# A change to a kernel

A Trainium2 kernel in raw Bass. Each change is traced through the code before it is run; then its result is given, and at the end why.

## The inputs

The reference program's inputs, by name, type and shape:

~~~text
L0_attn_x: float32 [1, 2048, 128]
L0_attn_phazor_init_re: float32 [128]
L0_attn_phazor_init_im: float32 [128]
L0_attn_phazor_angle: float32 [128]
L0_attn_ln_minus_ln_phazor_abs: float32 [128]
L0_attn_last_conv_re: float32 [128]
L0_attn_last_conv_im: float32 [128]
L0_attn_ln_phazor_scale: float32 [128]
L0_ffn_W_r: float32 [128, 128]
L0_ffn_W_k: float32 [128, 128]
L0_ffn_W_v: float32 [128, 128]
L0_ffn_mu_r: float32 [128]
L0_ffn_mu_k: float32 [128]
L1_attn_norm_g: float32 [128]
L1_attn_norm_b: float32 [128]
L1_attn_f_Win: float32 [512, 128]
L1_attn_f_convw: float32 [256, 1, 4]
L1_attn_f_convb: float32 [256]
L1_attn_f_Wx: float32 [40, 256]
L1_attn_f_Wdt: float32 [256, 8]
L1_attn_f_bdt: float32 [256]
L1_attn_f_Alog: float32 [256, 16]
L1_attn_f_D: float32 [256]
L1_attn_f_Wout: float32 [128, 256]
L1_attn_b_Win: float32 [512, 128]
L1_attn_b_convw: float32 [256, 1, 4]
L1_attn_b_convb: float32 [256]
L1_attn_b_Wx: float32 [40, 256]
L1_attn_b_Wdt: float32 [256, 8]
L1_attn_b_bdt: float32 [256]
L1_attn_b_Alog: float32 [256, 16]
L1_attn_b_D: float32 [256]
L1_attn_b_Wout: float32 [128, 256]
L1_ffn_ln1_g: float32 [128]
L1_ffn_ln1_b: float32 [128]
L1_ffn_ln2_g: float32 [128]
L1_ffn_ln2_b: float32 [128]
L1_ffn_wq: float32 [128, 128]
L1_ffn_bq: float32 [128]
L1_ffn_wk: float32 [128, 128]
L1_ffn_bk: float32 [128]
L1_ffn_wv: float32 [128, 128]
L1_ffn_bv: float32 [128]
L1_ffn_wo: float32 [128, 128]
L1_ffn_bo: float32 [128]
L1_ffn_gate_w: float32 [128, 8]
L1_ffn_gate_b: float32 [8]
L1_ffn_w1: float32 [8, 128, 512]
L1_ffn_b1: float32 [8, 512]
L1_ffn_w2: float32 [8, 512, 128]
L1_ffn_b2: float32 [8, 128]
~~~

## The kernel

This version passes the check below. Parts that the changes do not touch are left out, as marked.

~~~python
from contextlib import ExitStack
import numpy as np
import concourse.bass as bass
from concourse import mybir
F32 = mybir.dt.float32
BF16 = mybir.dt.bfloat16
I32 = mybir.dt.int32
ALU = mybir.AluOpType
ACT = mybir.ActivationFunctionType
AX = mybir.AxisListType
P = 128
T = 2048
NT = T // P
CH = 512
NCH = T // CH
TPC = CH // P
EPS = 1e-5
TWO_PI = 2 * np.pi
SIN_SCALE = 6.283185
ROUND = 12582912.0
NH, HD = 16, 8
NE, NF = 8, 512
NFB = NF // P
DI, NS, KC, DR = 256, 16, 4, 8
NB = DI // P
VECS = ["init_re", "init_im", "angle", "lnml", "lc_re", "lc_im", "ln_scale", "mu_r", "mu_k",
# ... lines 27 to 34 stand in the diff
    def enter_sem(self, nc, name):
        handle = nc.alloc_semaphore(name=name)
        self.sems.append(handle)
        return handle
    def end_stage(self, nc):
        nc.clear_and_free_semaphores(self.sems)
        nc.all_engine_barrier()
        self.sems = []
def natural(dram):
    return dram.rearrange("o (i p) d -> p (o i) d", p=P)
def layer0_stage(nc, S, dr):
    with ExitStack() as ctx:
        def sb(name, shape, dt=F32):
            return ctx.enter_context(nc.sbuf_tensor(name, shape, dt))
        def sem(name):
            return S.enter_sem(nc, name)
        X = sb("l0_x", [P, NT, P])
        XN = sb("l0_xn", [P, NT, P])
# ... lines 53 to 74 left out
        W = sb("l0_w", [P, 3, P])
        sc = sb("l0_sc", [P, 16])
        (decay, dec_s, r_abs, gate, freq, a_re, a_im, na_im, l_re, l_im, tmp1, tmp2, in_re, in_im, tmp3,
         _) = [sc[:, i:i + 1] for i in range(16)]
        ident_w = S.ident
        banks = S.banks
        x_in = [sem(f"l0_x_in{q}") for q in range(4)]
        vec_in, w_in = sem("l0_vec_in"), sem("l0_w_in")
        pool_c, dve_c, act_c = sem("l0_pool_chain"), sem("l0_dve_chain"), sem("l0_act_chain")
        ident_ready = sem("l0_ident_ready")
        tok_ready = sem("l0_tok_ready")
        decay_ready, decs_ready, rabs_ready = sem("l0_decay"), sem("l0_decs"), sem("l0_rabs")
# ... lines 87 to 94 left out
        block = ctx.enter_context(nc.Block())
        def V(name):
            return S.vec[:, VCOL[name]:VCOL[name] + 1]
        @block.sync
        def _(sp):
            sp.dma_start(S.vec[:, :], dr["vecs"]).then_inc(vec_in, 16)
            for q in range(4):
                sp.dma_start(X[:, 4 * q:4 * q + 4, :], natural(dr["x"])[:, 4 * q:4 * q + 4, :]).then_inc(x_in[q], 16)
            sp.dma_start(W[:, :, :], dr["w_mix"].rearrange("m c d -> c m d")).then_inc(w_in, 16)
            sp.wait_ge(w_in, 16)
        @block.gpsimd
        def _(pool):
# ... lines 107 to 111 left out
            pool.affine_select(out=S.ident[:, :], in_=S.ident[:, :], compare_op=ALU.not_equal, fill=1.0,
                               base=0, pattern=[[-1, P]], channel_multiplier=1).then_inc(ident_ready, 1)
# ... lines 114 to 159 left out
            def link(ins):
                count[0] += 1
                ins.then_inc(dve_c, 1)
                dve.wait_ge(dve_c, count[0])
# ... lines 164 to 303 left out
DM = DQ + 3
VW = 32
def attention_prep_stage(nc, S, dr):
    with ExitStack() as ctx:
        def sb(name, shape, dt=F32):
            return ctx.enter_context(nc.sbuf_tensor(name, shape, dt))
        def sem(name):
            return S.enter_sem(nc, name)
        W = sb("ap_w", [P, 3, P])
        bv = sb("ap_bv", [P, P])
        hn = sb("ap_hn", [P, T])
        rem = sb("ap_rem", [P, T])
        parts = sb("ap_parts", [P, 3, T], BF16)
        banks = S.banks
        w_in, dve_c = sem("ap_w_in"), sem("ap_dve_chain")
        ones_ready, ones_in = sem("ap_ones_ready"), sem("ap_ones_in")
        hn_ready, qk_psum, v_psum = sem("ap_hn"), sem("ap_qk_psum"), sem("ap_v_psum")
        f_ready, hi_ready, v_ready = sem("ap_f"), sem("ap_hi"), sem("ap_v")
        rem1_ready, parts_ready = sem("ap_rem1"), sem("ap_parts_ready")
        stored = [sem("ap_stored_q"), sem("ap_stored_k")]
        block = ctx.enter_context(nc.Block())
        def V(name):
            return S.vec[:, VCOL[name]:VCOL[name] + 1]
# ... lines 327 to 341 left out
        def _(pool):
            pool.memset(S.ones[:, :], 1.0).then_inc(ones_ready, 1)
        @block.scalar
        def _(act):
            for w, bias in enumerate(("bq", "bk")):
                if w:
                    act.wait_ge(parts_ready, w)
                    act.wait_ge(stored[0], 16)
                for c in range(NCH):
                    act.wait_ge(qk_psum, NCH * w + c + 1)
                    act.activation(rem[:, c * CH:(c + 1) * CH], banks[4 * w + c][:, :], ACT.Identity,
                                   bias=V(bias)).then_inc(f_ready, 1)
                act.wait_ge(f_ready, NCH * (w + 1))
                act.activation(parts[:, 0, :], rem[:, :], ACT.Copy).then_inc(hi_ready, 1)
# ... lines 356 to 358 left out
            def link(ins):
                count[0] += 1
                ins.then_inc(dve_c, 1)
                dve.wait_ge(dve_c, count[0])
# ... lines 363 to 391 left out
def attention_stage(nc, S, dr):
    with ExitStack() as ctx:
        def sb(name, shape, dt=F32):
            return ctx.enter_context(nc.sbuf_tensor(name, shape, dt))
        def sem(name):
            return S.enter_sem(nc, name)
# ... lines 398 to 414 left out
        o_bank, ring = S.banks[4], S.banks[5:8]
        loaded = [[sem(f"at_loaded{g}{jp}") for jp in range(HG // 2)] for g in range(NG)]
        mrow_in = sem("at_mrow_in")
        ring_full, ring_free = sem("at_ring_full"), sem("at_ring_free")
        neg_ready, split, m3_ready = sem("at_neg"), sem("at_split"), sem("at_m3")
# ... lines 420 to 422 left out
        block = ctx.enter_context(nc.Block())
# ... lines 424 to 669 left out
def attention_out_stage(nc, S, dr):
    with ExitStack() as ctx:
        def sb(name, shape, dt=F32):
            return ctx.enter_context(nc.sbuf_tensor(name, shape, dt))
        def sem(name):
            return S.enter_sem(nc, name)
        W = sb("ao_w", [P, P])
# ... lines 677 to 679 left out
        w_in, oT_psum, oT_ready, proj_done, dve_c = (sem("ao_w_in"), sem("ao_oT_psum"), sem("ao_oT_ready"),
                                                     sem("ao_proj"), sem("ao_dve_chain"))
        nat_ready = sem("ao_nat_ready")
        banks = S.banks
        block = ctx.enter_context(nc.Block())
        @block.sync
        def _(sp):
            sp.dma_start(W[:, :], dr["wo"]).then_inc(w_in, 16)
            sp.dma_start(bo[:, :], dr["bo"]).then_inc(w_in, 16)
            sp.wait_ge(w_in, 32)
        @block.scalar
        def _(act):
            for c in range(NCH):
                act.wait_ge(oT_psum, c + 1)
                act.activation(oT[:, c * CH:(c + 1) * CH], banks[c][:, :], ACT.Copy).then_inc(oT_ready, 1)
        @block.tensor
        def _(pe):
            for c in range(NCH):
                pe.wait_ge(nat_ready, c + 1)
                for i in range(TPC):
                    mm = pe.transpose(banks[c][:, P * i:P * (i + 1)], nat[:, TPC * c + i, :], S.ident[:, :])
                mm.then_inc(oT_psum, 1)
            pe.wait_ge(w_in, 32)
            for c in range(NCH):
                pe.wait_ge(oT_ready, c + 1)
                for i in range(TPC):
                    t = TPC * c + i
                    mm = pe.matmul(banks[4 + c][:, P * i:P * (i + 1)], oT[:, P * t:P * (t + 1)], W[:, :],
                                   start=True, stop=True)
                mm.then_inc(proj_done, 1)
        @block.vector
        def _(dve):
            for c in range(NCH):
                tiles = slice(TPC * c, TPC * (c + 1))
                dve.tensor_copy(nat[:, tiles, :].rearrange("p i (g d) -> p g i d", g=NG),
                                S.v[:, :, tiles, :]).then_inc(nat_ready, 1)
            dve.wait_ge(w_in, 32)
            for c in range(NCH):
# ... lines 718 to 720 left out
                dve.tensor_tensor(x2, x2, banks[4 + c][:, :].rearrange("p (i d) -> p i d", d=P), ALU.add).then_inc(dve_c, 1)
                dve.wait_ge(dve_c, 3 * c + 1)
                dve.tensor_tensor(x2, x2, bo[:, :].unsqueeze(1).to_broadcast([P, TPC, P]), ALU.add).then_inc(dve_c, 1)
                dve.wait_ge(dve_c, 3 * c + 2)
                dve.tensor_tensor(r, r, x2, ALU.add).then_inc(dve_c, 1)
def attention(nc, S, dr):
    with ExitStack() as ctx:
        S.qk_dram = [nc.dram_tensor(f"{n}_parts", [3, P, T], BF16).ap() for n in "qk"]
        S.v = ctx.enter_context(nc.sbuf_tensor("at_v", [P, NG, NT, HG * HD], F32))[:, :, :, :]
        S.identb = ctx.enter_context(nc.sbuf_tensor("identb", [P, P], BF16))
        with ExitStack() as big:
            S.qs = big.enter_context(nc.sbuf_tensor("at_qs", [P, 2, HG * T], BF16))
            S.ks = big.enter_context(nc.sbuf_tensor("at_ks", [P, 2, HG * T], BF16))
            S.qm = big.enter_context(nc.sbuf_tensor("at_qm", [P, 2, HG // 2 * T], BF16))
            S.km = big.enter_context(nc.sbuf_tensor("at_km", [P, 2, HG // 2 * T], BF16))
            with ExitStack() as c2:
                S.ones = c2.enter_context(nc.sbuf_tensor("at_ones", [3, T], BF16))
                attention_prep_stage(nc, S, dr)
                S.end_stage(nc)
            attention_stage(nc, S, dr)
            S.end_stage(nc)
# ... lines 742 to 748 stand in the diff
        def sb(n, shape, dt=F32):
            return ctx.enter_context(nc.sbuf_tensor(f"mp{name}_{n}", shape, dt))
# ... lines 751 to 889 stand in the diff
        def sb(n, shape, dt=F32):
# ... lines 891 to 981 stand in the diff
    with ExitStack() as ctx:
        def sem(n):
            return S.enter_sem(nc, f"mo{name}_{n}")
        w_out = ctx.enter_context(nc.sbuf_tensor(f"mo{name}_w", [P, NB, P], F32))
        nat = ctx.enter_context(nc.sbuf_tensor(f"mo{name}_nat", [P, NCH, CH], F32))
        w_load, out_psum, nat_ready, turned, added = sem("w_load"), sem("psum"), sem("nat_ready"), sem("turned"), sem("added")
        banks = S.banks
        block = ctx.enter_context(nc.Block())
        @block.sync
        def _(sp):
            sp.dma_start(w_out[:, :, :], dr["w_out"][d].rearrange("(b p) e -> p b e", p=P)).then_inc(w_load, 16)
            sp.wait_ge(w_load, 16)
        @block.tensor
        def _(pe):
            pe.wait_ge(w_load, 16)
            for c in range(NCH):
                for i in range(TPC):
                    t = TPC * c + i
                    for b in range(NB):
                        mm = pe.matmul(banks[c][:, P * i:P * (i + 1)], S.zs[:, b, P * t:P * (t + 1)], w_out[:, b, :],
                                       start=(b == 0), stop=(b == NB - 1))
                mm.then_inc(out_psum, 1)
# ... lines 1004 to 1008 left out
        def _(act):
            if d:
                for c in range(NCH):
                    act.wait_ge(out_psum, c + 1)
                    act.activation(nat[:, c, :], banks[c], ACT.Copy).then_inc(nat_ready, 1)
        @block.vector
        def _(dve):
            for c in range(NCH):
                if d == 0:
                    dve.wait_ge(out_psum, c + 1)
                    r = S.res[:, TPC * c:TPC * (c + 1), :]
                    dve.tensor_tensor(r, r, banks[c].rearrange("p (i d) -> p i d", d=P), ALU.add).then_inc(added, 1)
                else:
                    dve.wait_ge(turned, c + 1)
                    for i in range(TPC):
                        r = S.res[:, NT - 1 - (TPC * c + i), :]
                        dve.tensor_tensor(r, r, banks[4 + c][:, P * i:P * (i + 1)], ALU.add).then_inc(added, 1)
def mamba(nc, S, dr):
# ... lines 1027 to 1044 stand in the diff
    with ExitStack() as ctx:
        def sb(n, shape, dt=F32):
            return ctx.enter_context(nc.sbuf_tensor(f"xp_{n}", shape, dt))
        def sem(n):
            return S.enter_sem(nc, f"xp_{n}")
        st6, mv = sb("st6", [P, NT, 6]), sb("mv", [P, NT, 2])
        lnv, rstd = sb("lnv", [P, NT]), sb("rstd", [P, NT])
        xn = sb("xn", [P, NT, P])
# ... lines 1053 to 1056 left out
        banks = S.banks
        w_load, rank_ready, dve_c, act_c = sem("w_load"), sem("rank"), sem("dve_chain"), sem("act_chain")
        var_ready, rstd_ready, xn_ready, xn_psum, hn_ready = sem("var"), sem("rstd"), sem("xn_r"), sem("xn_psum"), sem("hn_r")
        lg_psum, oh_ready, ohT_psum, ohT_ready, b2_psum = sem("lg_psum"), sem("oh_r"), sem("ohT_psum"), sem("ohT_r"), sem("b2_psum")
        block = ctx.enter_context(nc.Block())
        def V(n):
            return S.vec[:, VCOL[n]:VCOL[n] + 1]
        @block.sync
        def _(sp):
            sp.dma_start(gw[:, :], dr["gate_w"]).then_inc(w_load, 16)
            sp.dma_start(gb[:, :], dr["gate_b"]).then_inc(w_load, 16)
            sp.dma_start(b2[:, :], dr["b2"]).then_inc(w_load, 16)
            sp.wait_ge(w_load, 48)
        @block.gpsimd
        def _(pool):
            pool.iota(rank_i[:, :], pattern=[[-1, NE]], base=NE, channel_multiplier=0).then_inc(rank_ready, 1)
        @block.scalar
        def _(act):
            act.wait_ge(var_ready, 1)
            act.activation(lnv[:, :], lnv[:, :], ACT.Ln).then_inc(act_c, 1)
            act.wait_ge(act_c, 1)
            act.activation(rstd[:, :], lnv[:, :], ACT.Exp, scale=-0.5).then_inc(rstd_ready, 1)
            for c in range(NCH):
                act.wait_ge(xn_psum, c + 1)
                act.activation(S.hn2[:, c * CH:(c + 1) * CH], banks[c], ACT.Identity, bias=V("ln2_b"),
                               scale=V("ln2_g")).then_inc(hn_ready, 1)
            for c in range(NCH):
                act.wait_ge(ohT_psum, c + 1)
                act.activation(ohT[:, c * CH:(c + 1) * CH], banks[c][0:NE, :], ACT.Copy).then_inc(ohT_ready, 1)
        @block.vector
        def _(dve):
            count = [0]
            def link(ins):
                count[0] += 1
                ins.then_inc(dve_c, 1)
                dve.wait_ge(dve_c, count[0])
            for i in range(NT):
                last = dve.bn_stats(st6[:, i, :], S.xn1[:, i, :])
            link(last)
            for i in range(NT):
                last = dve.bn_aggr(mv[:, i, :], st6[:, i, :])
# ... lines 1098 to 1146 left out
def moe_stage(nc, S, dr):
    with ExitStack() as ctx:
        def sb(n, shape, dt=F32):
            return ctx.enter_context(nc.sbuf_tensor(f"xe_{n}", shape, dt))
        def sem(n):
            return S.enter_sem(nc, f"xe_{n}")
        w1, w2, b1 = sb("w1", [P, 2, NF]), sb("w2", [P, 2, NFB, P]), sb("b1", [P, 2, NFB])
        mid = sb("mid", [P, 2, NFB, CH])
        banks = S.banks
        w_load = [sem("w_load0"), sem("w_load1")]
        mid_psum, mid_ready, y_psum, added = sem("mid_psum"), sem("mid_ready"), sem("y_psum"), sem("added")
        block = ctx.enter_context(nc.Block())
# ... lines 1159 to 1173 left out
        def _(act):
            with act.Fori(0, NP) as ep:
                for par in range(2):
                    for c in range(NCH):
                        step = NCH * par + c
                        act.wait_ge(y_psum, ep * (2 * NCH) + (step + 1))
                        for f in range(NFB):
                            act.wait_ge(mid_psum, ep * (2 * NCH * NFB) + (NFB * step + f + 1))
                            act.activation(mid[:, c % 2, f, :], banks[f], ACT.Relu,
                                           bias=b1[:, par, f:f + 1]).then_inc(mid_ready, 1)
        @block.vector
        def _(dve):
            dve.sem_inc(added, 2)
            with dve.Fori(0, NP) as ep:
                for par in range(2):
                    for c in range(NCH):
                        step = NCH * par + c
                        dve.wait_ge(y_psum, ep * (2 * NCH) + (step + 3))
                        for i in range(TPC):
                            t = TPC * c + i
                            ins = dve.scalar_tensor_tensor(
# ... lines 1195 to 1200 left out
        def _(pe):
# ... lines 1202 to 1209 left out
            def output(ep, par, c):
# ... lines 1211 to 1213 left out
                for i in range(TPC):
                    for f in range(NFB):
                        mm = pe.matmul(banks[4 + c % 2][:, P * i:P * (i + 1)], mid[:, c % 2, f, P * i:P * (i + 1)],
                                       w2[:, par, f, :], start=(f == 0), stop=(f == NFB - 1))
                mm.then_inc(y_psum, 1)
            with pe.Fori(0, NP) as ep:
                for par in range(2):
                    for c in range(NCH):
                        if c == 0:
                            pe.wait_ge(w_load[par], ep * 48 + 48)
                        hidden(ep, par, c)
                        if par or c:
                            output(ep, *divmod(NCH * par + c - 1, NCH))
                output(ep, 1, NCH - 1)
def moe(nc, S, dr):
    with ExitStack() as ctx:
        S.hn2 = ctx.enter_context(nc.sbuf_tensor("x_hn2", [P, T], F32))
        S.oh = ctx.enter_context(nc.sbuf_tensor("x_oh", [P, NT, NE], F32))
        moe_prep_stage(nc, S, dr)
        S.end_stage(nc)
        moe_stage(nc, S, dr)
        S.end_stage(nc)
def build(nc, dr, out, upto=9):
    with ExitStack() as ctx:
        S = Shared()
        S.sems = []
        S.ident = ctx.enter_context(nc.sbuf_tensor("ident", [P, P], F32))
        S.flip = ctx.enter_context(nc.sbuf_tensor("flip", [P, P], F32))
        S.vec = ctx.enter_context(nc.sbuf_tensor("vec", [P, NV], F32))
        S.res = ctx.enter_context(nc.sbuf_tensor("res", [P, NT, P], F32))
        S.xn1 = ctx.enter_context(nc.sbuf_tensor("xn1", [P, NT, P], F32))
        S.xh = ctx.enter_context(nc.sbuf_tensor("xh", [P, 2, T], F32))
        psum = ctx.enter_context(nc.psum_tensor("psum", [P, 8 * CH], F32))
        S.psum = psum
        S.banks = [psum[:, i * CH:(i + 1) * CH] for i in range(8)]
        S.sc01, S.sc23 = psum[:, 0:2 * CH], psum[:, 2 * CH:4 * CH]
        layer0_stage(nc, S, dr)
        S.end_stage(nc)
# ... lines 1252 to 1255 left out
            def _(sp):
                sp.dma_start(natural(out), S.res[:, :, :]).then_inc(out_done, 16)
                sp.wait_ge(out_done, 16)
STAGES = [attention, mamba, moe]
def pack(inputs):
    a = {k: np.asarray(v) for k, v in inputs.items()}
    out = {"x": a["L0_attn_x"]}
    col = {"init_re": a["L0_attn_phazor_init_re"], "init_im": a["L0_attn_phazor_init_im"],
           "angle": a["L0_attn_phazor_angle"], "lnml": a["L0_attn_ln_minus_ln_phazor_abs"],
           "lc_re": a["L0_attn_last_conv_re"], "lc_im": a["L0_attn_last_conv_im"],
           "ln_scale": a["L0_attn_ln_phazor_scale"], "mu_r": a["L0_ffn_mu_r"], "mu_k": a["L0_ffn_mu_k"],
           "norm_g": a["L1_attn_norm_g"], "norm_b": a["L1_attn_norm_b"], "bq": a["L1_ffn_bq"], "bk": a["L1_ffn_bk"]}
    for n in ("ln1_g", "ln1_b", "ln2_g", "ln2_b"):
        col[n] = a[f"L1_ffn_{n}"]
    for d in "fb":
        for b in range(NB):
# ... lines 1272 to 1281 stand in the diff
    for n in ("wq", "wk", "wv", "wo", "gate_w"):
        out[n] = a[f"L1_ffn_{n}"]
# ... lines 1284 to 1298 stand in the diff
    from concourse.bass_utils import run_bass_kernel_spmd
    nc = bacc.Bacc("TRN2", target_bir_lowering=False, num_devices=1)
    arrays = pack(inputs)
    dr = {k: nc.dram_tensor(f"in_{k}", v.shape, mybir.dt.from_np(v.dtype), kind="ExternalInput").ap()
          for k, v in arrays.items()}
    out = nc.dram_tensor("out_0", (1, T, P), F32, kind="ExternalOutput").ap()
    build(nc, dr, out)
    r = run_bass_kernel_spmd(nc, [{f"in_{k}": v for k, v in arrays.items()}], core_ids=[0])
    return r.results[0]["out_0"]
~~~

## The check

Each version is built for the chip and then run in the instruction-level simulator with its race detector on. The run must end, and the outputs must be finite and agree with the reference within bounds. A version can fail by a data race, a semaphore race, a deadlock, NaN or inf, wrong values, a read of memory that it has not written, or a refusal by the build. The simulator fills memory that was never written with NaN and refuses most reads of bytes that still belong to an earlier tile. The race detector takes semaphore waits and drains, with what follows from them, as order. Queue order serves between TensorE's matmuls and transposes, except in the row-tile case below; on another engine it does not order a compute instruction's write after an earlier compute instruction's read, whatever the distance. It also counts as data races, when nothing orders them, two engines on one PSUM bank and 32-partition quadrant, reads included; two matmuls from different row tiles of one tiling mode into one bank and quadrant; and two Pool instructions in which different Q7 cores both read or both write the same 16 partitions, the cores being counted from each operand's start partition. A wait on an engine's compute instruction covers its earlier compute instructions. Most reads of SBUF or PSUM bytes last written under another tensor's name are refused, padding included.

## Change 1, to the kernel above

~~~diff
--- before.py
+++ after.py
@@ -27,8 +27,6 @@
         "norm_g", "norm_b", "ln1_g", "ln1_b", "ln2_g", "ln2_b", "bq", "bk"]
 for _d in "fb":
     VECS += [f"{_d}_{n}{b}" for n in ("convb", "bdt", "D") for b in range(NB)]
-    VECS += [f"{_d}_convw{b}{k}" for b in range(NB) for k in range(KC)]
-    VECS += [f"{_d}_Alog{b}_{s}" for b in range(NB) for s in range(NS)]
 VCOL = {n: i for i, n in enumerate(VECS)}
 NV = len(VECS)
 class Shared:
@@ -742,7 +740,11 @@
         attention_out_stage(nc, S, dr)
         S.end_stage(nc)
 BC = 2 * NS
-BC3 = 3 * BC
+GC = 32
+SP4 = P // GC
+NQ = NS // SP4
+NJ = P // GC
+NTILE = (DI // GC) * NQ
 def mamba_prep_stage(nc, S, dr, d):
     name = "fb"[d]
     with ExitStack() as ctx:
@@ -751,139 +753,150 @@
         def sem(n):
             return S.enter_sem(nc, f"mp{name}_{n}")
         w_in_sb = sb("w_in", [P, 2 * DI])
-        w_x = sb("w_x", [P, NB, BC3 + DR])
+        taps = sb("taps", [P, KC, DI])
+        w_x = sb("w_x", [P, NB, BC + DR])
         w_dt = sb("w_dt", [P, DI])
-        xm = sb("xm", [P, T])
-        up = sb("up", [P, NB, T + KC - 1])
-        rem = xm
-        soft = up
-        mid = sb("mid", [P, T], BF16)
-        dtr = sb("dtr", [P, T])
-        banks, lo4, hi4 = S.banks, S.psum[:, 0:T], S.psum[:, T:2 * T]
-        w_load = sem("w_load")
-        pad_ready, xm_ready, dve_c, act_c, pool_c = sem("pad"), sem("xm_r"), sem("dve_chain"), sem("act_chain"), sem("pool_chain")
-        u_psum, u_out, z_psum, z_out = sem("u_psum"), sem("u_out"), sem("z_psum"), sem("z_out")
-        conv_ready, u_ready = sem("conv"), sem("u_ready")
-        xd_psum, hi_ready, dtr_ready, split_done = sem("xd_psum"), sem("hi"), sem("dtr_r"), sem("split")
-        dt_psum, relu_ready, soft_ready, aexp_ready = sem("dt_psum"), sem("relu"), sem("soft"), sem("aexp")
-        exp_ready = sem("exp_ready")
+        xm = sb("xm", [P, KC - 1 + T])
+        bcx = sb("bcx", [BC + DR, T])
+        soft, dt, dtu = sb("soft", [P, NB, T]), sb("dt", [P, NB, T]), sb("dtu", [P, NB, T])
+        ring = S.banks
+        R = len(ring)
+        w_load, taps_in, alog_in = sem("w_load"), sem("taps_in"), sem("alog_in")
+        pad_ready, xm_ready, taps_ready, consts = sem("pad"), sem("xm_r"), sem("taps_r"), sem("consts")
+        ring_full, ring_free = sem("ring_full"), sem("ring_free")
+        exp_ready, ln_ready, dt_ready, dtu_ready = sem("exp_r"), sem("ln_r"), sem("dt_r"), sem("dtu_r")
+        bc_stored, dt_stored, dtu_stored = sem("bc_st"), sem("dt_st"), sem("dtu_st")
+        aexp_ready = sem("aexp")
         block = ctx.enter_context(nc.Block())
+        UZ = 2 * NB * NCH
+        ORDER = [("x", 0)]
+        for c in range(NCH):
+            if c + 1 < NCH:
+                ORDER.append(("x", c + 1))
+            ORDER += [("d", c, b) for b in range(NB)]
+        USE = {key: UZ + n for n, key in enumerate(ORDER)}
         def V(n):
             return S.vec[:, VCOL[n]:VCOL[n] + 1]
+        def cols(c):
+            return slice(c * CH, (c + 1) * CH)
         @block.sync
         def _(sp):
+            for k in range(KC):
+                sp.dma_start(taps[:, k, :], dr["taps"][d, k:k + 1, :].to_broadcast([P, DI])).then_inc(taps_in, 16)
             sp.dma_start(w_in_sb[:, :], dr["w_in"][d]).then_inc(w_load, 16)
             sp.dma_start(w_x[:, :, :], dr["w_x"][d].rearrange("(b p) e -> p b e", p=P)).then_inc(w_load, 16)
-            sp.dma_start(w_dt[BC3:BC3 + DR, :], dr["w_dt"][d]).then_inc(w_load, 16)
-            sp.wait_ge(w_load, 48)
+            sp.dma_start(w_dt[BC:BC + DR, :], dr["w_dt"][d]).then_inc(w_load, 16)
+            sp.dma_start(S.aneg[:, :], dr["alog"][d]).then_inc(alog_in, 16)
+            for c in range(NCH):
+                sp.wait_ge(ring_free, USE["x", c] + 1)
+                sp.dma_start(S.bc_dram[:, cols(c)], bcx[0:BC, cols(c)]).then_inc(bc_stored, 16)
+            for c in range(NCH):
+                sp.wait_ge(dt_ready, c + 1)
+                sp.dma_start(S.dt_dram.rearrange("(b p) t -> p b t", p=P)[:, :, cols(c)],
+                             dt[:, :, cols(c)]).then_inc(dt_stored, 16)
+                sp.wait_ge(dtu_ready, c + 1)
+                sp.dma_start(S.dtu_dram.rearrange("(b p) t -> p b t", p=P)[:, :, cols(c)],
+                             dtu[:, :, cols(c)]).then_inc(dtu_stored, 16)
+            sp.wait_ge(alog_in, 16)
+            sp.wait_ge(bc_stored, 16 * NCH)
+            sp.wait_ge(dt_stored, 16 * NCH)
+            sp.wait_ge(dtu_stored, 16 * NCH)
         @block.gpsimd
         def _(pool):
-            pool.memset(up[:, :, 0:KC - 1], 0.0).then_inc(pad_ready, 1)
-            if d == 0:
-                pool.memset(S.sel[:, :], 0.0).then_inc(pool_c, 1)
-                sel = S.sel[:, :].rearrange("k (j m) -> k j m", m=P)
-                for r in range(3):
-                    pool.wait_ge(pool_c, r + 1)
-                    pool.affine_select(out=sel, in_=sel, compare_op=ALU.not_equal, fill=1.0, base=-BC * r,
-                                       pattern=[[-1, BC], [0, P]], channel_multiplier=1).then_inc(pool_c, 1)
+            pool.memset(xm[:, 0:KC - 1], 0.0).then_inc(pad_ready, 1)
+            for c in range(NCH):
+                pool.wait_ge(dt_ready, c + 1)
+                pool.tensor_tensor(dtu[:, :, cols(c)], dt[:, :, cols(c)], S.u[:, :, cols(c)],
+                                   ALU.mult).then_inc(dtu_ready, 1)
         @block.scalar
         def _(act):
-            for b in range(NB):
-                act.wait_ge(u_psum, b + 1)
-                act.activation(up[:, b, KC - 1:KC - 1 + T], (lo4, hi4)[b], ACT.Copy).then_inc(u_out, 1)
-            for b in range(NB):
-                act.wait_ge(z_psum, b + 1)
-                act.activation(S.zs[:, b, :], (lo4, hi4)[b], ACT.Silu).then_inc(z_out, 1)
-            for b in range(NB):
-                act.wait_ge(conv_ready, b + 1)
-                act.activation(S.u[:, b, :], S.dt[:, b, :], ACT.Silu).then_inc(u_ready, 1)
-            act.wait_ge(xd_psum, 1)
-            act.activation(dtr[BC3:BC3 + DR, :], S.psum[BC3:BC3 + DR, 0:T], ACT.Copy).then_inc(dtr_ready, 1)
-            act.wait_ge(dtr_ready, 1)
-            act.activation(S.bc[:, :], S.psum[0:BC3, 0:T], ACT.Copy).then_inc(hi_ready, 1)
-            a0 = VCOL[f"{name}_Alog0_0"]
-            act.activation(S.aneg[:, :], S.vec[:, a0:a0 + NB * NS], ACT.Exp).then_inc(aexp_ready, 1)
-            for b in range(NB):
-                act.wait_ge(dt_psum, b + 1)
-                sf = soft[:, b, 0:T]
-                act.activation(sf, (hi4, lo4)[b], ACT.Abs, bias=V(f"{name}_bdt{b}")).then_inc(act_c, 1)
-            for b in range(NB):
-                sf = soft[:, b, 0:T]
-                act.wait_ge(act_c, b + 1)
-                act.activation(sf, sf, ACT.Exp, scale=-1.0).then_inc(exp_ready, 1)
-            for b in range(NB):
-                sf = soft[:, b, 0:T]
-                act.wait_ge(exp_ready, b + 1)
-                act.activation(sf, sf, ACT.Ln, bias=1.0).then_inc(soft_ready, 1)
+            use = 0
+            for c in range(NCH):
+                for b in range(NB):
+                    act.wait_ge(ring_full, use + 1)
+                    act.activation(S.u[:, b, cols(c)], ring[use % R], ACT.Silu, bias=V(f"{name}_convb{b}"))\
+                        .then_inc(ring_free, 1)
+                    use += 1
+                for b in range(NB):
+                    act.wait_ge(ring_full, use + 1)
+                    act.activation(S.zs[:, b, cols(c)], ring[use % R], ACT.Silu).then_inc(ring_free, 1)
+                    use += 1
+            act.wait_ge(alog_in, 16)
+            act.activation(S.aneg[:, :], S.aneg[:, :], ACT.Exp).then_inc(aexp_ready, 1)
+            for key in ORDER:
+                act.wait_ge(ring_full, use + 1)
+                if key[0] == "x":
+                    act.activation(bcx[:, cols(key[1])], ring[use % R][0:BC + DR, :], ACT.Copy).then_inc(ring_free, 1)
+                else:
+                    _, c, b = key
+                    act.activation(soft[:, b, cols(c)], ring[use % R], ACT.Abs, bias=V(f"{name}_bdt{b}"))
+                    act.activation(dt[:, b, cols(c)], ring[use % R], ACT.Relu, bias=V(f"{name}_bdt{b}"))\
+                        .then_inc(ring_free, 1)
+                    if b == NB - 1:
+                        act.wait_ge(ring_free, use + 1)
+                        act.activation(soft[:, :, cols(c)], soft[:, :, cols(c)], ACT.Exp, scale=-1.0).then_inc(exp_ready, 1)
+                use += 1
+            for c in range(NCH):
+                act.wait_ge(exp_ready, c + 1)
+                act.activation(soft[:, :, cols(c)], soft[:, :, cols(c)], ACT.Ln, bias=1.0).then_inc(ln_ready, 1)
         @block.vector
         def _(dve):
-            count = [0]
-            def link(ins):
-                count[0] += 1
-                ins.then_inc(dve_c, 1)
-                dve.wait_ge(dve_c, count[0])
-            dve.tensor_scalar(xm[:, :], S.xh[:, d, :], V("norm_g"), V("norm_b"), ALU.mult, ALU.add).then_inc(xm_ready, 1)
+            for c in range(NCH):
+                dve.tensor_scalar(xm[:, KC - 1 + c * CH:KC - 1 + (c + 1) * CH], S.xh[:, d, cols(c)], V("norm_g"), V("norm_b"),
+                                  ALU.mult, ALU.add).then_inc(xm_ready, 1)
+                if c == 0:
+                    dve.wait_ge(taps_in, 16 * KC)
+                    dve.wait_ge(w_load, 48)
+                    dve.tensor_tensor(taps[:, :, :], taps[:, :, :],
+                                      w_in_sb[:, 0:DI].unsqueeze(1).to_broadcast([P, KC, DI]), ALU.mult).then_inc(taps_ready, 1)
             for b in range(NB):
-                link(dve.tensor_scalar(S.diag[:, b, :], S.ident[:, :], V(f"{name}_D{b}"), None, ALU.mult))
-            dve.wait_ge(pad_ready, 1)
-            for b in range(NB):
-                dve.wait_ge(u_out, b + 1)
-                acc = S.dt[:, b, :]
-                link(dve.tensor_scalar(acc, up[:, b, 0:T], V(f"{name}_convw{b}0"), V(f"{name}_convb{b}"),
-                                       ALU.mult, ALU.add))
-                for k in range(1, KC):
-                    ins = dve.scalar_tensor_tensor(out=acc, in0=up[:, b, k:k + T], scalar=V(f"{name}_convw{b}{k}"),
-                                                   in1=acc, op0=ALU.mult, op1=ALU.add)
-                    if k < KC - 1:
-                        link(ins)
-                    else:
-                        ins.then_inc(conv_ready, 1)
-            dve.wait_ge(hi_ready, 1)
-            link(dve.tensor_tensor(rem[0:BC3, :], S.psum[0:BC3, 0:T], S.bc[:, :], ALU.subtract))
-            dve.tensor_copy(S.bc[BC:2 * BC, :], rem[BC:2 * BC, :])
-            link(dve.tensor_copy(mid[2 * BC:BC3, :], rem[2 * BC:BC3, :]))
-            dve.tensor_tensor(S.bc[2 * BC:BC3, :], rem[2 * BC:BC3, :], mid[2 * BC:BC3, :],
-                              ALU.subtract).then_inc(split_done, 1)
+                dve.tensor_scalar(S.diag[:, b, :], S.ident[:, :], V(f"{name}_D{b}"), None, ALU.mult).then_inc(consts, 1)
+            for s in range(SP4):
+                rows = slice(GC * s, GC * (s + 1))
+                dve.tensor_copy(S.stack[rows, :], S.ident[rows, rows]).then_inc(consts, 1)
             dve.wait_ge(aexp_ready, 1)
-            link(dve.tensor_scalar(S.aneg[:, :], S.aneg[:, :], -1.0, None, ALU.mult))
-            for b in range(NB):
-                dve.wait_ge(act_c, b + 1)
-                dve.tensor_scalar(S.dt[:, b, :], (hi4, lo4)[b], V(f"{name}_bdt{b}"), 0.0, ALU.add,
-                                  ALU.max).then_inc(relu_ready, 1)
-            for b in range(NB):
-                dve.wait_ge(relu_ready, b + 1)
-                dve.wait_ge(soft_ready, b + 1)
-                link(dve.tensor_tensor(S.dt[:, b, :], S.dt[:, b, :], soft[:, b, 0:T], ALU.add))
-                link(dve.tensor_tensor(S.dtu[:, b, :], S.dt[:, b, :], S.u[:, b, :], ALU.mult))
+            dve.tensor_scalar(S.aneg[:, :], S.aneg[:, :], -1.0, None, ALU.mult).then_inc(consts, 1)
+            for c in range(NCH):
+                dve.wait_ge(ring_free, USE["d", c, NB - 1] + 1)
+                dve.wait_ge(ln_ready, c + 1)
+                dve.tensor_tensor(dt[:, :, cols(c)], dt[:, :, cols(c)], soft[:, :, cols(c)], ALU.add).then_inc(dt_ready, 1)
         @block.tensor
         def _(pe):
+            use = 0
             pe.wait_ge(w_load, 48)
-            pe.wait_ge(xm_ready, 1)
-            for which, done, free in ((0, u_psum, None), (1, z_psum, u_out)):
+            pe.wait_ge(taps_ready, 1)
+            pe.wait_ge(pad_ready, 1)
+            for c in range(NCH):
+                pe.wait_ge(xm_ready, c + 1)
                 for b in range(NB):
-                    if free is not None:
-                        pe.wait_ge(free, b + 1)
-                    for c in range(NCH):
-                        col = DI * which + P * b
-                        mm = pe.matmul(banks[4 * b + c], w_in_sb[:, col:col + P], xm[:, c * CH:(c + 1) * CH],
-                                       start=True, stop=True)
-                    mm.then_inc(done, 1)
-            pe.wait_ge(z_out, 1)
-            pe.wait_ge(u_ready, NB)
-            for c in range(NCH):
+                    if use >= R:
+                        pe.wait_ge(ring_free, use - R + 1)
+                    for k in range(KC):
+                        mm = pe.matmul(ring[use % R], taps[:, k, P * b:P * (b + 1)], xm[:, c * CH + k:(c + 1) * CH + k],
+                                       start=(k == 0), stop=(k == KC - 1))
+                    mm.then_inc(ring_full, 1)
+                    use += 1
                 for b in range(NB):
-                    mm = pe.matmul(banks[c][0:BC3 + DR, :], w_x[:, b, :], S.u[:, b, c * CH:(c + 1) * CH],
-                                   start=(b == 0), stop=(b == NB - 1))
-            mm.then_inc(xd_psum, 1)
-            pe.wait_ge(dtr_ready, 1)
-            pe.wait_ge(z_out, NB)
-            for b in range(NB):
-                if b:
-                    pe.wait_ge(split_done, 1)
-                for c in range(NCH):
-                    mm = pe.matmul(banks[(4, 0)[b] + c], w_dt[BC3:BC3 + DR, P * b:P * (b + 1)],
-                                   dtr[BC3:BC3 + DR, c * CH:(c + 1) * CH], start=True, stop=True)
-                mm.then_inc(dt_psum, 1)
+                    if use >= R:
+                        pe.wait_ge(ring_free, use - R + 1)
+                    pe.matmul(ring[use % R], w_in_sb[:, DI + P * b:DI + P * (b + 1)],
+                              xm[:, KC - 1 + c * CH:KC - 1 + (c + 1) * CH], start=True, stop=True).then_inc(ring_full, 1)
+                    use += 1
+            for key in ORDER:
+                pe.wait_ge(ring_free, use - R + 1)
+                if key[0] == "x":
+                    c = key[1]
+                    pe.wait_ge(ring_free, 2 * NB * c + NB)
+                    for b in range(NB):
+                        mm = pe.matmul(ring[use % R][0:BC + DR, :], w_x[:, b, :], S.u[:, b, cols(c)],
+                                       start=(b == 0), stop=(b == NB - 1))
+                else:
+                    _, c, b = key
+                    pe.wait_ge(ring_free, USE["x", c] + 1)
+                    mm = pe.matmul(ring[use % R], w_dt[BC:BC + DR, P * b:P * (b + 1)], bcx[BC:BC + DR, cols(c)],
+                                   start=True, stop=True)
+                mm.then_inc(ring_full, 1)
+                use += 1
 def mamba_scan_stage(nc, S, dr, d):
     name = "fb"[d]
     with ExitStack() as ctx:
@@ -891,91 +904,168 @@
             return ctx.enter_context(nc.sbuf_tensor(f"ms{name}_{n}", shape, dt))
         def sem(n):
             return S.enter_sem(nc, f"ms{name}_{n}")
-        inject = sb("inject", [P, 2, NB, CH])
-        crow = sb("crow", [P, 2, CH])
-        hc = sb("hc", [P, 2, NB, CH])
-        b_bank, c_bank, y_bank, decay = S.banks[0:2], S.banks[2:4], S.banks[4:6], S.banks[6:8]
-        b_spread, injected, c_spread, c_copied = sem("b_spread"), sem("injected"), sem("c_spread"), sem("c_copied")
-        decay_ready, scanned, weighted, summed = sem("decay_r"), sem("scanned"), sem("weighted"), sem("summed")
-        y_free = sem("y_free")
-        NK = NCH * NS
+        PB = NQ * NJ
+        PC = NB * PB
+        NK = NCH * PC
+        ND, NI, NH2 = 3, 4, 2
+        def at(k):
+            c, rest = divmod(k, PC)
+            b, rest = divmod(rest, PB)
+            return (c, b) + divmod(rest, NJ)
+        def on_pool(k):
+            c, b, q, j = at(k)
+            return j == 0 or (j == 2 and q % 2 == 1)
+        pool_tiles = [k for k in range(PC) if on_pool(k)]
+        NP_ = len(pool_tiles)
+        by_pool = [0]
+        for k in range(NK):
+            by_pool.append(by_pool[-1] + on_pool(k))
+        by_dve = [k - n for k, n in enumerate(by_pool)]
+        dts, dus = sb("dts", [P, 2, NJ, CH]), sb("dus", [P, 2, NJ, CH])
+        bs, cs = sb("bs", [P, 2, NQ, CH]), sb("cs", [P, 2, NQ, CH])
+        inject = sb("inject", [P, NI, CH])
+        hp = sb("hp", [P, NP_, CH])
+        last = sb("last", [P, PC])
+        hc = sb("hc", [P, 2, NJ, CH])
+        decay, hv, y_bank = S.banks[0:ND], S.banks[3:5], S.banks[5:7]
+        dt_in, du_in = [sem("dt_in0"), sem("dt_in1")], [sem("du_in0"), sem("du_in1")]
+        bc_in = [sem("bc_in0"), sem("bc_in1")]
+        decay_ready, injected, scanned, kept = sem("decay_r"), sem("injected"), sem("scanned"), sem("kept")
+        pool_weighed, dve_weighed, summed, y_free = sem("pool_w"), sem("dve_w"), sem("summed"), sem("y_free")
         block = ctx.enter_context(nc.Block())
-        def cols(k):
-            return slice((k // NS) * CH, (k // NS + 1) * CH)
+        def cols(c):
+            return slice(c * CH, (c + 1) * CH)
+        @block.sync
+        def _(sp):
+            for i in range(NCH * NB):
+                c, b = divmod(i, NB)
+                if i >= 2:
+                    sp.wait_ge(decay_ready, PB * (i - 1))
+                    sp.wait_ge(injected, PB * (i - 1))
+                rows = slice(P * b, P * (b + 1))
+                for s in range(SP4):
+                    part = slice(GC * s, GC * (s + 1))
+                    sp.dma_start(dts[part, i % 2, :, :], S.dt_dram[rows, cols(c)].rearrange("(j p) t -> p j t", p=GC))\
+                        .then_inc(dt_in[i % 2], 16)
+                    sp.dma_start(dus[part, i % 2, :, :], S.dtu_dram[rows, cols(c)].rearrange("(j p) t -> p j t", p=GC))\
+                        .then_inc(du_in[i % 2], 16)
+                if b == 0:
+                    if c >= 2:
+                        sp.wait_ge(injected, PC * (c - 1))
+                        sp.wait_ge(pool_weighed, by_pool[PC * (c - 1)])
+                        sp.wait_ge(dve_weighed, by_dve[PC * (c - 1)])
+                    for s in range(SP4):
+                        part = slice(GC * s, GC * (s + 1))
+                        for t, off in ((bs, 0), (cs, NS)):
+                            sp.dma_start(t[part, c % 2, :, :],
+                                         S.bc_dram[off:off + NS, cols(c)].rearrange("(o q s) t -> s o q t", o=1, s=SP4)[s]
+                                         .to_broadcast([GC, NQ, CH])).then_inc(bc_in[c % 2], 16)
+            for par in range(2):
+                sp.wait_ge(dt_in[par], 16 * SP4 * NCH * NB // 2)
+                sp.wait_ge(du_in[par], 16 * SP4 * NCH * NB // 2)
+                sp.wait_ge(bc_in[par], 16 * 2 * SP4 * NCH // 2)
         @block.scalar
         def _(act):
+            def keep(k):
+                if k >= 0 and not on_pool(k) and k + PC < NK:
+                    act.wait_ge(scanned, k + 1)
+                    act.activation(last[:, k % PC:k % PC + 1], hv[by_dve[k] % NH2][:, CH - 1:CH], ACT.Copy)\
+                        .then_inc(kept, 1)
             for k in range(NK):
-                n = k % NS
-                for b in range(NB):
-                    if k >= 1:
-                        act.wait_ge(scanned, NB * (k - 1) + b + 1)
-                    act.activation(decay[b], S.dt[:, b, cols(k)], ACT.Exp,
-                                   scale=S.aneg[:, NS * b + n:NS * b + n + 1]).then_inc(decay_ready, 1)
-                act.wait_ge(c_spread, k + 1)
-                if k >= 2:
-                    act.wait_ge(weighted, NB * (k - 1))
-                act.activation(crow[:, k % 2, :], c_bank[k % 2], ACT.Copy).then_inc(c_copied, 1)
+                c, b, q, j = at(k)
+                i = k // PB
+                if k % PB == 0:
+                    act.wait_ge(dt_in[i % 2], 16 * SP4 * (i // 2 + 1))
+                if k >= ND:
+                    act.wait_ge(scanned, k - ND + 1)
+                n = NQ * (NJ * b + j) + q
+                act.activation(decay[k % ND], dts[:, i % 2, j, :], ACT.Exp, scale=S.aneg[:, n:n + 1]).then_inc(decay_ready, 1)
+                keep(k - 2)
+            keep(NK - 2)
+            keep(NK - 1)
         @block.vector
         def _(dve):
-            def gate(c):
-                dve.wait_ge(summed, NS * (c + 1))
-                for b in range(NB):
-                    gated = S.zs[:, b, c * CH:(c + 1) * CH]
-                    dve.tensor_tensor(gated, gated, y_bank[b], ALU.mult).then_inc(y_free, 1)
+            def weigh(k):
+                if k < 0 or on_pool(k):
+                    return
+                c, b, q, j = at(k)
+                r = k // NJ
+                dve.wait_ge(scanned, k + 1)
+                dve.wait_ge(bc_in[c % 2], 16 * 2 * SP4 * (c // 2 + 1))
+                if r >= 2:
+                    dve.wait_ge(summed, r - 1)
+                dve.tensor_tensor(hc[:, r % 2, j, :], hv[by_dve[k] % NH2], cs[:, c % 2, q, :], ALU.mult).then_inc(dve_weighed, 1)
+            def gate(i):
+                c, b = divmod(i, NB)
+                dve.wait_ge(summed, NQ * (i + 1))
+                gated = S.zs[:, b, cols(c)]
+                dve.tensor_tensor(gated, gated, y_bank[i % 2], ALU.mult).then_inc(y_free, 1)
             for k in range(NK):
-                c, n = divmod(k, NS)
-                dve.wait_ge(b_spread, k + 1)
-                if k >= 2:
-                    dve.wait_ge(scanned, NB * (k - 1))
-                dve.tensor_tensor(inject[:, k % 2, :, :], S.dtu[:, :, cols(k)],
-                                  b_bank[k % 2].unsqueeze(1).to_broadcast([P, NB, CH]), ALU.mult).then_inc(injected, 1)
-                for b in range(NB):
-                    dve.wait_ge(decay_ready, NB * k + b + 1)
-                    dve.wait_ge(injected, k + 1)
+                c, b, q, j = at(k)
+                dve.wait_ge(decay_ready, k + 1)
+                dve.wait_ge(injected, k + 1)
+                if on_pool(k):
+                    n = pool_tiles.index(k % PC)
+                    h = hp[:, n, :]
+                    before = h[:, CH - 1:CH]
                     if c:
-                        dve.wait_ge(weighted, NB * (k - NS) + b + 1)
-                        dve.wait_ge(scanned, NB * (k - NS) + b + 1)
-                    dve.tensor_tensor_scan(S.h[:, b, n, :], decay[b], inject[:, k % 2, b, :],
-                                           S.h[:, b, n, CH - 1:CH] if c else 0.0, ALU.mult, ALU.add).then_inc(scanned, 1)
-                if c and n == 0:
-                    gate(c - 1)
-            gate(NCH - 1)
+                        dve.wait_ge(scanned, k - PC + 1)
+                        dve.wait_ge(pool_weighed, by_pool[k - PC] + 1)
+                else:
+                    h = hv[by_dve[k] % NH2]
+                    before = last[:, k % PC:k % PC + 1]
+                    if by_dve[k] >= NH2:
+                        dve.wait_ge(dve_weighed, by_dve[k] - NH2 + 1)
+                        dve.wait_ge(kept, min(by_dve[k] - NH2 + 1, by_dve[NK - PC]))
+                    if c:
+                        dve.wait_ge(kept, by_dve[k - PC] + 1)
+                dve.tensor_tensor_scan(h, decay[k % ND], inject[:, k % NI, :], before if c else 0.0,
+                                       ALU.mult, ALU.add).then_inc(scanned, 1)
+                weigh(k - 1)
+                if k % PB == 6 and k >= PB:
+                    gate(k // PB - 1)
+            weigh(NK - 1)
+            gate(NCH * NB - 1)
         @block.gpsimd
         def _(pool):
+            def weigh(k):
+                if k < 0 or not on_pool(k):
+                    return
+                c, b, q, j = at(k)
+                r = k // NJ
+                pool.wait_ge(scanned, k + 1)
+                if r >= 2:
+                    pool.wait_ge(summed, r - 1)
+                pool.tensor_tensor(hc[:, r % 2, j, :], hp[:, pool_tiles.index(k % PC), :], cs[:, c % 2, q, :],
+                                   ALU.mult).then_inc(pool_weighed, 1)
             for k in range(NK):
-                pool.wait_ge(c_copied, k + 1)
-                if k >= 2:
-                    pool.wait_ge(summed, k - 1)
-                for b in range(NB):
-                    pool.wait_ge(scanned, NB * k + b + 1)
-                    pool.tensor_tensor(hc[:, k % 2, b, :], S.h[:, b, k % NS, :], crow[:, k % 2, :],
-                                       ALU.mult).then_inc(weighted, 1)
+                c, b, q, j = at(k)
+                i = k // PB
+                if k % PB == 0:
+                    pool.wait_ge(du_in[i % 2], 16 * SP4 * (i // 2 + 1))
+                    pool.wait_ge(bc_in[c % 2], 16 * 2 * SP4 * (c // 2 + 1))
+                if k >= NI:
+                    pool.wait_ge(scanned, k - NI + 1)
+                pool.tensor_tensor(inject[:, k % NI, :], dus[:, i % 2, j, :], bs[:, c % 2, q, :], ALU.mult).then_inc(injected, 1)
+                weigh(k - NI + 1)
+            for k in range(NK - NI + 1, NK):
+                weigh(k)
         @block.tensor
         def _(pe):
-            def spread(k):
-                n = k % NS
-                if k >= 2:
-                    pe.wait_ge(injected, k - 1)
-                pe.matmul(b_bank[k % 2], S.sel[:, P * n:P * (n + 1)], S.bc[:, cols(k)],
-                          start=True, stop=True).then_inc(b_spread, 1)
-                if k >= 2:
-                    pe.wait_ge(c_copied, k - 1)
-                pe.matmul(c_bank[k % 2], S.sel[:, P * (NS + n):P * (NS + n + 1)], S.bc[:, cols(k)],
-                          start=True, stop=True).then_inc(c_spread, 1)
-            spread(0)
-            spread(1)
-            for k in range(NK):
-                c, n = divmod(k, NS)
-                if k + 2 < NK:
-                    spread(k + 2)
-                for b in range(NB):
-                    if n == 0:
-                        if c:
-                            pe.wait_ge(y_free, NB * (c - 1) + b + 1)
-                        pe.matmul(y_bank[b], S.diag[:, b, :], S.u[:, b, cols(k)], start=True, stop=False)
-                for b in range(NB):
-                    pe.wait_ge(weighted, NB * k + b + 1)
-                    mm = pe.matmul(y_bank[b], S.ident[:, :], hc[:, k % 2, b, :], start=False, stop=(n == NS - 1))
+            for r in range(NK // NJ):
+                i, q = divmod(r, NQ)
+                c, b = divmod(i, NB)
+                if q == 0:
+                    if i >= 2:
+                        pe.wait_ge(y_free, i - 1)
+                    for j in range(NJ):
+                        pe.matmul(y_bank[i % 2][GC * j:GC * (j + 1), :], S.diag[:, b, GC * j:GC * (j + 1)],
+                                  S.u[:, b, cols(c)], start=True, stop=False, tile_position=(0, GC * j))
+                pe.wait_ge(pool_weighed, by_pool[NJ * (r + 1)])
+                pe.wait_ge(dve_weighed, by_dve[NJ * (r + 1)])
+                for j in range(NJ):
+                    mm = pe.matmul(y_bank[i % 2][GC * j:GC * (j + 1), :], S.stack[:, :], hc[:, r % 2, j, :],
+                                   start=False, stop=(q == NQ - 1), tile_position=(0, GC * j))
                 mm.then_inc(summed, 1)
 def mamba_out_stage(nc, S, dr, d):
     name = "fb"[d]
@@ -1027,18 +1117,17 @@
     with ExitStack() as ctx:
         def sb(n, shape, dt=F32):
             return ctx.enter_context(nc.sbuf_tensor(f"m_{n}", shape, dt))
-        S.u, S.zs, S.dt, S.dtu = (sb(n, [P, NB, T]) for n in ("u", "zs", "dt", "dtu"))
-        S.bc = sb("bc", [BC3, T], BF16)
-        S.sel = sb("sel", [BC3, BC * P], BF16)
-        S.aneg = sb("aneg", [P, NB * NS])
+        S.u, S.zs = (sb(n, [P, NB, T]) for n in ("u", "zs"))
+        S.aneg = sb("aneg", [P, NTILE])
         S.diag = sb("diag", [P, NB, P])
+        S.stack = sb("stack", [P, GC])
+        S.dt_dram, S.dtu_dram = (nc.dram_tensor(f"m_{n}", [DI, T], F32).ap() for n in ("dt", "dtu"))
+        S.bc_dram = nc.dram_tensor("m_bc", [BC, T], F32).ap()
         for d in range(2):
             mamba_prep_stage(nc, S, dr, d)
             S.end_stage(nc)
-            with ExitStack() as c2:
-                S.h = c2.enter_context(nc.sbuf_tensor(f"m_h{d}", [P, NB, NS, CH], F32))
-                mamba_scan_stage(nc, S, dr, d)
-                S.end_stage(nc)
+            mamba_scan_stage(nc, S, dr, d)
+            S.end_stage(nc)
             mamba_out_stage(nc, S, dr, d)
             S.end_stage(nc)
 def moe_prep_stage(nc, S, dr):
@@ -1272,10 +1361,6 @@
             rows = slice(P * b, P * (b + 1))
             for n in ("convb", "bdt", "D"):
                 col[f"{d}_{n}{b}"] = a[f"L1_attn_{d}_{n}"][rows]
-            for k in range(KC):
-                col[f"{d}_convw{b}{k}"] = a[f"L1_attn_{d}_convw"][rows, 0, k]
-            for s in range(NS):
-                col[f"{d}_Alog{b}_{s}"] = a[f"L1_attn_{d}_Alog"][rows, s]
     out["b1"] = a["L1_ffn_b1"].reshape(NE, NFB, P).transpose(0, 2, 1)
     out["vecs"] = np.stack([col[n] for n in VECS], axis=1)
     out["w_mix"] = np.stack([a[f"L0_ffn_W_{n}"].T for n in "rkv"])
@@ -1284,15 +1369,18 @@
     for n in ("bv", "bo", "gate_b"):
         out[n] = np.broadcast_to(a[f"L1_ffn_{n}"][None, :], (P,) + a[f"L1_ffn_{n}"].shape)
     out["w1"], out["w2"], out["b2"] = a["L1_ffn_w1"], a["L1_ffn_w2"], a["L1_ffn_b2"]
-    w_in, w_x, w_dt, w_out = [], [], [], []
+    w_in, w_x, w_dt, w_out, taps, alog = [], [], [], [], [], []
     for d in "fb":
         w_in.append(a[f"L1_attn_{d}_Win"].T)
         wx = a[f"L1_attn_{d}_Wx"].T
-        bc = wx[:, DR:]
-        w_x.append(np.concatenate([bc, bc, bc, wx[:, :DR]], axis=1))
+        w_x.append(np.concatenate([wx[:, DR:], wx[:, :DR]], axis=1))
+        taps.append(a[f"L1_attn_{d}_convw"][:, 0, :].T)
+        al = a[f"L1_attn_{d}_Alog"].reshape(DI // GC, GC, NS // SP4, SP4)
+        alog.append(al.transpose(3, 1, 0, 2).reshape(P, NTILE))
         w_dt.append(a[f"L1_attn_{d}_Wdt"].T)
         w_out.append(a[f"L1_attn_{d}_Wout"].T)
     out["w_in"], out["w_x"], out["w_dt"], out["w_out"] = (np.stack(w) for w in (w_in, w_x, w_dt, w_out))
+    out["taps"], out["alog"] = np.stack(taps), np.stack(alog)
     return {k: np.ascontiguousarray(v) for k, v in out.items()}
 def kernel(**inputs):
     import concourse.bacc as bacc
~~~

### Trace

1. Hunks in order.
- VECS loses convw and Alog columns.
- New constants: GC=32, SP4=4, NQ=4, NJ=4, NTILE=32.
- Prep: taps folded into `w_in`, `xm` padded, an 8-bank ring (`ring_full`, `ring_free`), dt, dtu and B/C stored to DRAM, `S.aneg` loaded by DMA.
- Scan: 32-channel by 4-state tiles; `decay` in banks 0-2, `hv` in 3-4, `y_bank` in 5-6; new `hp`, `last`, `hc`, `dts`, `dus`, `bs`, `cs`; semaphores `kept`, `pool_weighed`, `dve_weighed`.
- `mamba`: buffers replaced, `S.stack` and DRAM scratch added, S.h dropped.
- `pack`: new `taps` and `alog`, shorter `w_x`.

2. Packing. The removed VECS names lose their `col` entries too, and no printed changed line still calls them. `alog` goes to (s, p, group, q), so partition 32s+p, column 4*group+q. The scan uses `n = NQ * (NJ * b + j) + q`, with group 4b+j. B/C rows come from `"(o q s) t -> s o q t"`, state 4q+s. These agree.

3. Prep convolution. `xm` holds 3 pad columns. Chunk 0 with k=3 reads columns 3 to 514, which chunk 0 writes; k=0 reads 0 to 511, covered by `pad_ready`. Chunk 3 with k=3 ends at column 2050, the last. Chunk c needs only chunks up to c, and `pe.wait_ge(xm_ready, c + 1)` gives them. The in-place taps product waits for 64 on `taps_in` and 48 on `w_load`, both full totals.

4. Prep ring. UZ=16, and ORDER is x0 x1 d00 d01 x2 d10 d11 x3 d20 d21 d30 d31, ending at use 27. PE use 8 waits `ring_free` 1, and use 27 waits 20. Does x for chunk 3 see its u? It waits 2*2*3+2=14; uses 12 and 13 are those u copies. d00 waits USE[x,0]+1=17, so `bcx` is written. Its operands both start at partition 32 with K=8, legal, and its slot was released before the write. Closed.

5. Softplus. The Abs has no increment, but the following Relu on the same engine has one, and `act.wait_ge(ring_free, use + 1)` covers both. Ln waits `exp_ready`; DVE waits `ring_free` and `ln_ready`; Pool's read of `S.u` follows through `dt_ready`. No two engines are left together on a prep bank. SP waits for the totals of all stores, so the scan's DRAM loads follow them past the stage barrier.

6. Scan loads. For i=2 SP waits `decay_ready` and `injected` at 16, all of i=0, so slot 0 is free and `dt_in[0]`'s first wait of 64 has been met. For c=2 it also waits 32 injections and both weighing counts. Can i=2's increments meet i=0's wait? No, SP issues them only after it has passed.

7. Scan tiles. PC=32, NK=128. Pool takes j=0, and j=2 for odd q: 12 tiles in `hp`. DVE tiles go to `hv[by_dve[k] % 2]`. k=1 goes to bank 3, k=2 (q=0, j=2) to bank 4, k=3 to bank 3. k=3 waits `dve_weighed` 1 and `kept` 1, so overwriting is ordered after both readers of k=1. Carry at k=33 waits `kept` by_dve[1]+1=1. The last chunk caps the `kept` wait with `min(...)`, equal to the total issued. Closed.

8. y accumulation. Each j writes quadrant j with K=128, M=32, one row tile, with its own start=True over its own quadrant. `hc` slots wait `summed` r-1. The gate for i runs at k=16(i+1)+6, after every tile of i has been scanned and weighed, so no cycle appears. y bank i%2 waits `y_free` i-1.

9. Two readers of `hv`: are they ordered against each other? ACT's `keep(k)` waits `scanned` k+1 and reads `hv[by_dve[k] % NH2][:, CH - 1:CH]`. DVE's `weigh(k)` waits `scanned` k+1 and reads the whole same bank. Take k=1. DVE at iteration 2 waits `decay_ready` 3 and `injected` 3, scans k=2 into bank 4, then `weigh(1)` waits `scanned` 2 and `bc_in[0]` 128, r=0 so no `summed`, and reads bank 3. ACT at its iteration 3 waits `scanned` 1, issues exp 3, then `keep(1)` waits `scanned` 2 and reads bank 3.

10. Does another wait order that pair? `decay_ready` 3 covers ACT only through exp 2, and before exp 2 there is no keep(1), which sits after exp 3. DVE's first `kept` wait of at least 1 is at k=3, after `weigh(1)` was issued. ACT never waits `dve_weighed`; `keep(1)` asks only for the scan. So neither order is forced. The Trainium skill's PSUM page says ScalarE and VectorE on one bank × quadrant collide, reads against reads included, even at different columns.

11. Middle trip: k=17, c=0, b=1, q=0, j=1. `weigh(17)` runs after scan 18, which waits `decay_ready` 19, covering exp 18 and keeps up to 15. `keep(17)` follows exp 19 and waits `scanned` 18. Again unordered. On the last chunk `k + PC < NK` stops keeps, so the pattern holds for chunks 0 to 2.

12. Other places. `decay` banks: ACT writes k after `scanned` k-2, ordered with the DVE reader of k-3. Stack copies use matching 32-aligned rows. Space in the scan is about 183 KB, well below the limit. Operands are legal: Pool touches only SBUF, and each DVE op has at most one PSUM tensor input except the scan, whose carry and inject are in SBUF.

13. Weighing. Values, counts and addresses trace correctly and no deadlock was found. What remains is the unordered pair of reads on banks 3 and 4 by ACT `keep` and DVE `weigh`, present in the dependency graph regardless of timing and first at k=1 of the first scan. The race detector should report it as a PSUM bank conflict.

Verdict before the run: it fails with a data race (chance of passing: 6 in 100).

### Result

The version failed with a data race.

~~~text
PsumBankConflict: PSUM bank conflict (core 0): DVE READ(psum) and the earlier Activation READ(psum) both use PSUM bank 3, partitions 0-31, and nothing orders them: the earlier instruction is Activation instruction #622 and engine DVE is only synchronized with Activation instructions through #620.
Prior Instruction I-9771 : ACT Activation wait:S[msf_scanned]>=2 out=[dt.float32@msf_last_set+1:[[32, 128], [1, 1]]] in=[dt.float32@psum_set+2047:[[4096, 128], [1, 1]], 0, 1, 0] func=ActivationFunctionType.Copy  update:S[msf_kept]++1
Current Instruction I-10158 : DVE TensorTensor wait:S[msf_bc_in0]>=128 out=[dt.float32@msf_hc_set+512:[[4096, 128], [1, 512]]] in=[dt.float32@psum_set+1536:[[4096, 128], [1, 512]], dt.float32@msf_cs_set:[[4096, 128], [1, 512]]] op=AluOpType.mult  update:S[msf_dve_w]++1
~~~

## Trying a fix

Steps 9 and 10 named this pair: Activation #622 is `keep(1)` reading column 511 of bank 3 (`psum_set+2047`), I-10158 is DVE's `weigh(1)`. DVE is synchronized only through #620, exp 2. The weighing must wait for that tile's `kept` count wherever a keep exists.

~~~diff
--- before.py
+++ after.py
@@ -993,4 +993,6 @@
                 dve.wait_ge(scanned, k + 1)
                 dve.wait_ge(bc_in[c % 2], 16 * 2 * SP4 * (c // 2 + 1))
+                if k + PC < NK:
+                    dve.wait_ge(kept, by_dve[k] + 1)
                 if r >= 2:
                     dve.wait_ge(summed, r - 1)
~~~

Each `weigh(k)` now follows `keep(k)`, whose increment is number `by_dve[k] + 1`; the guard matches the one in `keep`, so the last chunk waits for nothing missing. The new risk is a cycle: `keep(k)` follows exp k+2, which needs `scanned` k, and itself needs k+1, while DVE has already issued scan k+1. No cycle arises, and no space is added. A later fault hidden by this one remains possible. Chance of passing: 87 in 100.

The patched version passed the check.

The run confirms that the wait on `kept` in `weigh` removes the conflict and closes no cycle; the patched version was not run on a chip. It cures the fault by giving one order to the two reads, and gives up their overlap: DVE now weighs a DVE tile of chunks 0 to 2 only after its keep. The order could also be set in `keep`, by a wait on `dve_weighed`.

## Why change 1 failed

Any two engines on one PSUM bank and quadrant must be ordered, reads included; the check states this, as does the Trainium skill's PSUM page. Before the change the state lay in SBUF as `S.h`, and DVE took the carry from there, so no ACT read met it in PSUM.

The fault could also show on a chip: that page measured ScalarE reads against VectorE reads raising `PSUM_COLLISION` and returning wrong data.

The trace in hindsight. The trace's forecast was right, and by the reported cause. Steps 9 and 10 decided it.

Step 1, "taps folded into `w_in`", is the wrong way round: the product with `w_in_sb` is written into `taps`. The step also lists `hc` as new, but the scan had a buffer `hc` before the change, of another shape.

Step 8, "The gate for i runs at k=16(i+1)+6", is false for i=7: that gives 134, while NK is 128. That gate runs after the loop, behind `weigh(NK - 1)`.

Step 12, "at most one PSUM tensor input except the scan", is false: the scan also has just one, `decay[k % ND]`.

The trace named no second fault, and none showed in the run of the patched version. Its middle trip at k=17 is the same pair of reads, ordered there by the new `kept` wait in `weigh`.

To carry over. When a change lets two engines use one PSUM bank and 32-partition quadrant, even only to read, check that waits or drains, directly or through other instructions, order the two accesses; a shared wait on the producer does not order two readers against each other, whichever columns they read.
